# A change to a kernel

A Trainium2 kernel in raw Bass. Each change is traced through the code before it is run; then its result is given, and at the end why.

## The inputs

From the reference program:

~~~python
kernel_name = 'mk_xattn_ffn_d1_seqx_r4_2b2fab'
~~~

The reference program's inputs, by name, type and shape:

~~~text
x: float32 [16, 128, 256]
ctx_1024: float32 [16, 128, 256]
mask_Bx1x1xS2_ik0: int32 [16, 1, 1, 128]
mask_1x1xSxS2_ik0: int32 [1, 1, 128, 128]
L0_xattn_Wq: float32 [256, 256]
L0_xattn_bq: float32 [256]
L0_xattn_Wk: float32 [256, 256]
L0_xattn_bk: float32 [256]
L0_xattn_Wv: float32 [256, 256]
L0_xattn_bv: float32 [256]
L0_ffn_Ws1: float32 [256, 1024]
L0_ffn_bs1: float32 [1024]
L0_ffn_Ws2: float32 [512, 256]
L0_ffn_bs2: float32 [256]
L0_ffn_We1: float32 [12, 256, 1536]
L0_ffn_be1: float32 [12, 1536]
L0_ffn_We2: float32 [12, 768, 256]
L0_ffn_be2: float32 [12, 256]
L0_ffn_Wr: float32 [256, 12]
L0_ffn_br: float32 [12]
~~~

## The kernel

This version passes the check below. Parts that the changes do not touch are left out, as marked.

~~~python
import concourse.bass as bass
from concourse import mybir
P = 128
B, S, D = 16, 128, 256
H, HD = 16, 16
N = B * S
PAIRS = B // 2
E = 12
HR, HS = 3 * D, 2 * D
KC = D // P
TAU = 1.5
EPS = 1e-5
FILL = -1e30
TILES = N // P
SLOTS = (2 * N + (P - 1) * E + (E - 2)) // P
# ... lines 16 to 34 left out
def build(nc, x_d, ctx_d, pad_d, sub_d, wq_d, wk_d, wv_d, bias_d, bst_d, tab_d, ws1_d, ws2_d, w1_d,
# ... lines 36 to 49 left out
    def put(name, shape, dt, where=at):
        t = nc.alloc_sbuf_tensor_at(name, shape, dt, offset=where[0])
        offset_of[name] = where[0]
        where[0] += (size(shape, dt) + 31) // 32 * 32
        return t
# ... lines 55 to 189 left out
    ps_t = nc.alloc_psum_tensor("ps_t", [P, 2, 512], f32)
# ... lines 191 to 196 left out
        return nc.alloc_semaphore(name)
    ident_in, const_in, x_in, x_next_in, x_third_in, x_rest_in, ctx_in, ctx_next_in, wq_in, wk_in, wv_in = map(sem, (
        "ident_in", "const_in", "x_in", "x_next_in", "x_third_in", "x_rest_in", "ctx_in", "ctx_next_in",
        "wq_in", "wk_in", "wv_in"))
    bias_in, mask_in, pad_rest_in, zero_out, shared_in = map(sem, (
        "bias_in", "mask_in", "pad_rest_in", "zero_out", "shared_in"))
    masks_ready, wk_hi, wq_hi, wv_hi, wk_lo, wq_lo, wv_lo = map(sem, (
        "masks_ready", "wk_hi", "wq_hi", "wv_hi", "wk_lo", "wq_lo", "wv_lo"))
    bias_cut_done, bias_ready, cut_ready, c_hi, c_split = map(sem, (
        "bias_cut_done", "bias_ready", "cut_ready", "c_hi", "c_split"))
    scores_ready, shifted, maxed, exp_done, pt_ready, pt_copied, pv_done, normed = map(sem, (
        "scores_ready", "shifted", "maxed", "exp_done", "pt_ready", "pt_copied", "pv_done", "normed"))
    ot_copied, ot_ready = sem("ot_copied"), sem("ot_ready")
    added, idents_ready, setup_ready = sem("added"), sem("idents_ready"), sem("setup_ready")
    router_in = sem("router_in")
    v_ones = sem("v_ones")
    xb_ready, xb_hi, xb_free, ln1_var, ln1_rs, ln2_var, ln2_rs, xn1_ready, xn2_ready, xn2_saved = map(sem, (
        "xb_ready", "xb_hi", "xb_free", "ln1_var", "ln1_rs", "ln2_var", "ln2_rs", "xn1_ready",
        "xn2_ready", "xn2_saved"))
    vstep, nstep, ln1_bn, pstep, pstep2, pconv = map(sem, (
        "vstep", "nstep", "ln1_bn", "pstep", "pstep2", "pconv"))
    zero_ready = sem("zero_ready")
    chosen_ready, ranks_ready, tables_ready, rows_ready, scattered, ex_ready, gap_ready = map(sem, (
        "chosen_ready", "ranks_ready", "tables_ready", "rows_ready", "scattered", "ex_ready", "gap_ready"))
    out_rows_ready = sem("out_rows_ready")
    xt_ready, xt_hi, xt_lo = map(sem, ("xt_ready", "xt_hi", "xt_lo"))
    xrow_in = [sem("xrow_in0"), sem("xrow_in1")]
    y_out = [sem("y_out0"), sem("y_out1")]
    up_ready = [sem(f"up_ready{i}") for i in range(3)]
    up_copied = [sem(f"up_copied{i}") for i in range(3)]
    first_bias_in, up_bias_in = sem("first_bias_in"), sem("up_bias_in")
    gelu_done = [sem(f"gelu_done{i}") for i in range(3)]
    hid_done = [sem(f"hid_done{i}") for i in range(3)]
    ht_ready = [sem(f"ht_ready{i}") for i in range(3)]
    ht_hi = [sem(f"ht_hi{i}") for i in range(3)]
    ht_lo = [sem(f"ht_lo{i}") for i in range(3)]
    y_ready, y_done, shared_bias_in, sel_down_ready = map(sem, (
        "y_ready", "y_done", "shared_bias_in", "sel_down_ready"))
    y_half = sem("y_half")
    xg_ready, xg_hi, xg_lo, chunk_up, gated, hidden, hidden_hi, hidden_lo, down_done, sums_ready, sums_done = map(sem, (
        "xg_ready", "xg_hi", "xg_lo", "chunk_up", "gated", "hidden", "hidden_hi", "hidden_lo",
        "down_done", "sums_ready", "sums_done"))
    raw1_in, raw2_in, conv_hi, converted = map(sem, ("raw1_in", "raw2_in", "conv_hi", "converted"))
    gathered = [sem(f"gathered{t}") for t in range(TILES)]
    combined, stored = sem("combined"), sem("stored")
    HI = ["k", "q", "xT"]
    FIRST = ["xT", "k", "q", "v"]
    HI_FIRST = [s for s in FIRST if s in HI]
    first_bank = [ps_s[:, 0, :], ps_x[:, :], ps_s[:, 1, :], ps_t[:, 1, :]]
    def keys_of(km, a):
        return km[:, a, :, :, :].rearrange("p r b t -> p (r b t)")
    MASK_A, MASK_B = 2, 8
    BATCHES = ((0, 8), (8, 12), (12, 16))
    BATCH_OF = {PAIRS - 2: 0, PAIRS - 1: 1}
    def batch_in(p):
        return BATCH_OF.get(p) if isinstance(p, int) else None
    def order(p, first, last):
        if last:
            return ["r", "l", "n"]
        if first:
            return ["xT", "k", "q", "v", "xT"]
# ... lines 258 to 265 stand in the diff
        if isinstance(p, int) and p in (1, PAIRS - 1):
            return len(FIRST) + 5 if p == 1 else base_of(PAIRS - 2, False) + 8
        return 6 * p + len(FIRST) - 3
    def index_of(s, p, first, last, again=False):
        todo = order(p, first, last)
        return base_of(p, first) + (todo.index(s, todo.index(s) + 1) if again else todo.index(s))
    def bank_of(s, p, first, last, again=False):
        return index_of(s, p if isinstance(p, int) else 0, first, last, again) % 2
    def hi_index(s, p, first, again=False):
        if first:
            return len(HI_FIRST) + (["xT", "k", "q", "xT"].index(s, 1 if again else 0))
        return len(HI_FIRST) + 4 + (p - 1) * 3 + HI.index(s)
    def each_pair(eng, body):
        body(0, 0, True, False)
        body(1, 1, False, False)
        with eng.Fori(0, (PAIRS - 4) // 2) as i:
            body(i * 2 + 2, 0, False, False)
            body(i * 2 + 3, 1, False, False)
        body(PAIRS - 2, 0, False, False)
        body(PAIRS - 1, 1, False, True)
    UNITS = 4 * PAIRS
    PIECES = HR // D
    CHUNKS = HS // P
    FRONT_G = 3
    GROUPS = TILES // 2
    FRONT = 2 * FRONT_G
    BACK_PLACE = E % RING
    def chunk(g, c):
        return CHUNKS * g + c
    def chunk_buf(g, c):
        return chunk(g - FRONT_G if g >= FRONT_G else g, c) % 3
    FILLS, FILL_ROWS = 8, REGIONS * REGION // (8 * P)
    LAST_R = base_of(PAIRS - 1, False)
    PAIR_STEPS_END = base_of(PAIRS - 1, False) + len(order(PAIRS - 1, False, True))
    block = nc.Block()
    with block:
        @block.sync
        def _(sp):
            def load_ctx(pp):
                sp.dma_start(c_raw[:, :, :], ctx_d[:, bass.ds(pp * 256, 256)].rearrange("(c p) n -> p c n", p=P))\
                    .then_inc(ctx_in, 16)
            load_ctx(0)
            sp.dma_start(x_all[:, 0:2 * D].rearrange("p (t d) -> p t d", d=D),
                         x_d[0:2 * P, :].rearrange("(t p) d -> p t d", p=P)).then_inc(x_in, 16)
            sp.dma_start(wq_raw[:, :, :], wq_d.rearrange("(c p) n -> p c n", p=P)).then_inc(wq_in, 16)
            sp.dma_start(const[:, P:], const_d[:, P:]).then_inc(const_in, 16)
            sp.dma_start(sub_b[:, :], sub_d).then_inc(mask_in, 16)
            sp.dma_start(pad_b[:, 0:MASK_A * S], pad_d[0:MASK_A * S].partition_broadcast(P)).then_inc(mask_in, 16)
            sp.dma_start(wv_raw[:, :, :], wv_d.rearrange("(c p) n -> p c n", p=P)).then_inc(wv_in, 16)
            sp.dma_start(bias_raw[:, :], tab_d).then_inc(bias_in, 16)
            sp.dma_start(x_all[:, 2 * D:4 * D].rearrange("p (t d) -> p t d", d=D),
                         x_d[2 * P:4 * P, :].rearrange("(t p) d -> p t d", p=P)).then_inc(x_next_in, 16)
            sp.dma_start(ctx_next[:, :, :], ctx_d[:, 256:512].rearrange("(c p) n -> p c n", p=P)).then_inc(ctx_next_in, 16)
            sp.dma_start(x_all[:, 4 * D:6 * D].rearrange("p (t d) -> p t d", d=D),
                         x_d[4 * P:6 * P, :].rearrange("(t p) d -> p t d", p=P)).then_inc(x_third_in, 16)
            sp.dma_start(pad_b[:, MASK_A * S:], pad_d[MASK_A * S:].partition_broadcast(P)).then_inc(pad_rest_in, 16)
            sp.dma_start(x_all[:, 6 * D:].rearrange("p (t d) -> p t d", d=D),
                         x_d[6 * P:, :].rearrange("(t p) d -> p t d", p=P)).then_inc(x_rest_in, 16)
            sp.dma_start(wr[:, :, :], wr_d.rearrange("(c p) n -> p c n", p=P)).then_inc(router_in, 16)
            sp.dma_start(br[:, :], br_d.partition_broadcast(P)).then_inc(router_in, 16)
            sp.wait_ge(c_split, 1)
# ... lines 327 to 391 left out
        def _(pe):
# ... lines 393 to 398 left out
            def step(s, pp, par, idx, bank, first=False, parts=(0, 1)):
                if not first and 0 in parts:
                    pe.wait_ge(xb_free, idx - 1)
                ps = first_bank[idx] if first else step_bank[bank]
                if s == "xT":
# ... lines 404 to 434 left out
            def router(s, q, idx, bank, router_free=None):
                if s == "r":
                    pe.wait_ge(xb_free, idx - 1)
                    pe.wait_ge(xn2_ready, q + 1)
                    last = transposes(step_bank[bank], xn2p, 2)
                else:
                    pe.wait_ge(xb_free, router_free)
                    for b in range(2):
                        for c in range(KC):
                            last = pe_.matmul(step_bank[bank][:, b * E:(b + 1) * E], xn2T[:, c, b * P:(b + 1) * P],
                                              wr[:, c, :], start=c == 0, stop=c == KC - 1)
                last.then_inc(xb_ready, 1)
# ... lines 447 to 458 left out
            def rank_step(idx, bank, batch):
                pe.wait_ge(xb_free, idx - 1)
                pe.wait_ge(chosen_ready, batch + 1)
                ranks(step_bank[bank], batch).then_inc(xb_ready, 1)
# ... lines 463 to 476 left out
            def prob_transposes(batch, g, bank=0, copied=0):
# ... lines 478 to 480 left out
                for j in range(4):
                    last = pe_.transpose(ps_t[:, bank, j * P:(j + 1) * P], prob[g // 2][:, g % 2, j, :], ident)
                last.then_inc(pt_ready, 1)
            def values(b, par, batch, groups=(0, 1, 2, 3)):
                for g in groups:
                    pe.wait_ge(pt_copied, batch * 4 + g + 1)
                    if g == 0 and not (isinstance(batch, int) and batch == 0):
                        pe.wait_ge(normed, batch)
                    for j in range(4):
                        last = pe_.matmul(ps_o[32 * j:32 * j + VW, g * P:(g + 1) * P], v_sb[par][:, b, 4 * g + j, :],
                                          probT[:, g, j, :], start=True, stop=True)
                    last.then_inc(pv_done, 1)
# ... lines 493 to 497 left out
            SPIN = 1
            def spin(n, out=ps_o[:, 0:D]):
                for _ in range(n):
                    pe_.matmul(out, y_row[:, 0, 0:P], y_row[:, 1, :], start=True, stop=True)
            pe.wait_ge(zero_ready, 1)
            spin(7)
            pe.wait_ge(ident_in, 16)
            for n, s in enumerate(FIRST):
                if s == "k":
                    pe.wait_ge(wk_lo, 1)
                if s == "q":
                    spin(4)
                    pe.wait_ge(wq_lo, 1)
                    pe.wait_ge(xb_free, FIRST.index("xT") + 1)
                if s == "v":
                    pe.wait_ge(wv_lo, 1)
                step(s, 0, 0, n, None, True)
            pe.wait_ge(idents_ready, 1)
            pe.wait_ge(masks_ready, 1)
            pe.wait_ge(v_ones, 2)
            def x_group(g):
                pe.wait_ge(xn2_saved, 16 * (g + 1))
                if g:
                    pe.wait_ge(xg_lo, g)
                if g == FRONT_G:
                    pe.wait_ge(xt_lo, SLOTS)
                for c in range(KC):
                    for b in range(2):
                        a = (2 * g + b) * D + c * P
                        last = pe_.transpose(ps_x[:, (2 * c + b) * P:(2 * c + b + 1) * P], xn2_all[:, a:a + P], ident)
                last.then_inc(xg_ready, 1)
            def last_pair(p, par):
                old, b0 = p * 2 - 1, p * 2
                pe.wait_ge(xb_free, base_of(p, False))
                prob_transposes(old, 0)
                prob_transposes(old, 1, 1, 1)
                prob_transposes(old, 2, 0, 1)
                prob_transposes(old, 3, 1, 1)
                x_group(0)
                values(1, 1 - par, old)
                prob_transposes(b0, 0, 0, 1)
                out_transposes(old)
                scores(p, par, 1)
                prob_transposes(b0, 1, 1, 1)
                prob_transposes(b0, 2, 0, 1)
                prob_transposes(b0, 3, 1, 1)
                pe.wait_ge(xg_lo, 1)
                spin(SPIN, ps_x[:, 0:D])
                values(0, par, b0)
                prob_transposes(b0 + 1, 0, 0, 1)
                out_transposes(b0)
            def pair(p, par, first, last):
                if last:
                    last_pair(p, par)
                    return
                todo = order(p, first, last)
                def put(s, parts=(0, 1), again=False):
                    if s not in todo:
                        return
                    idx, bank = index_of(s, p, first, last, again), bank_of(s, p, first, last, again)
                    if s == "n":
                        rank_step(idx, bank, batch_in(p))
                    elif s in ("r", "l"):
                        router(s, p - 2, idx, bank, index_of("r", p, first, last) + 1)
                    elif s in ("R", "L"):
                        router(s.lower(), p - 1, idx, bank, index_of("R", p, first, last) + 1)
                    else:
                        step(s, p + (2 if s == "xT" and (again or not first) else 1), 1 - par, idx, bank, parts=parts)
                def next_scores():
                    pe.wait_ge(xb_free, index_of("v", p, first, last) + 1)
                    pe.wait_ge(masks_ready, 2 if first else 3)
                    pe.wait_ge(router_in, 32)
                    scores(p + 1, 1 - par, 0)
                if first:
                    pe.wait_ge(xb_free, len(FIRST) - 1)
                    scores(p, par, 0)
                    put("xT")
                    put("k")
                    put("q")
                    scores(p, par, 1)
                else:
                    prev = p * 2 - 1
                    put("r")
# ... lines 581 to 611 stand in the diff
                    put("R")
                    out_transposes(cur)
                    put("L")
            each_pair(pe, pair)
            def weights(place, a, width):
                return ring[:, bass.ds(place, 1), a:a + width].rearrange("p o n -> p (o n)")
            def chunk_ups(g, c, place):
                if c == 0:
                    pe.wait_ge(xg_lo, g + 1)
                if g == FRONT_G and c < PIECES:
                    pe.wait_ge(hid_done[c], SLOTS)
                elif g == FRONT_G:
                    pe.wait_ge(ht_lo[2], SLOTS)
                elif g:
                    pe.wait_ge(hidden, chunk(g, c) - CHUNKS + 1)
                col = (c // 2) * 2 * D + (c % 2) * P
                for half in range(2):
                    n = 0
                    for off, x in ((0, xgh), (0, xgl), (W1S, xgh)):
                        for k in range(KC):
                            last = pe_.matmul(ps_s[:, c, half * D:(half + 1) * D],
                                              weights(place, off + k * 2 * HS + half * D + col, P), x[:, k, :],
                                              start=n == 0, stop=n == 5)
                            n += 1
                last.then_inc(chunk_up, 1)
            def chunk_down(g, c, place):
                b = chunk_buf(g, c)
                pe.wait_ge(hidden_lo, chunk(g, c) + 1)
                if c == 0 and g:
                    pe.wait_ge(sums_done, g)
                if c == 0 and g == FRONT_G:
                    pe.wait_ge(y_done, SLOTS)
                    pe.wait_ge(ht_lo[0], SLOTS)
                a = 2 * W1S + c * 2 * D
                for t in range(2):
                    out = sum_bank[t]
                    pe_.matmul(out, hTh[b][:, t, :], weights(place, a, D), start=c == 0, stop=False)
                    pe_.matmul(out, hTh[b][:, t, :], weights(place, a + D, D), start=False, stop=False)
                    last = pe_.matmul(out, hTl[b][:, t, :], weights(place, a, D), start=False, stop=False)
                last.then_inc(down_done, 1)
                if c == CHUNKS - 1:
                    for t in range(2):
                        last = pe_.matmul(sum_bank[t], sel_s[:, :], bias_tab[:, :],
                                          start=False, stop=True)
                    last.then_inc(sums_ready, 1)
            def up(s, i, place):
                if i == 0:
                    pe.wait_ge(xt_lo, s + 1)
                if isinstance(s, int) and s == 0:
                    pe.wait_ge(hidden, chunk(FRONT_G, 0) - 1)
                else:
                    pe.wait_ge(hid_done[i], s)
                n = 0
                for x, off in ((xTh, 0), (xTh, W1R), (xTl, 0)):
                    for c in range(KC):
                        last = pe_.matmul(ps_s[:, i, :], x[:, c, :], weights(place, off + c * 2 * HR + i * 2 * D, 2 * D),
                                          start=n == 0, stop=n == 5)
                        n += 1
                last.then_inc(up_ready[i], 1)
            def hid_transposes(s, i):
# ... lines 672 to 699 left out
            def last_ranks():
                pe.wait_ge(chosen_ready, len(BATCHES))
                bank = ps_t[:, 1, :]
                t0, t1 = BATCHES[-1]
                ranks(bank, len(BATCHES) - 1)
                out = bank[:, (t1 - t0) * E:(t1 - t0 + 1) * E]
# ... lines 706 to 709 left out
            def tile(s, place, prev, slot_next=None):
# ... lines 711 to 717 left out
                down(s - 1, prev)
# ... lines 719 to 724 left out
            TURN = 10
# ... lines 726 to 731 left out
            router("r", PAIRS - 2, LAST_R, 0)
            values(1, 1, B - 1)
            chunk_ups(0, 1, SH)
            out_transposes(B - 1)
            router("l", PAIRS - 2, LAST_R + 1, 1, LAST_R + 1)
            chunk_ups(0, 2, SH)
            pe.wait_ge(xb_free, LAST_R + 2)
# ... lines 739 to 741 left out
            pe.wait_ge(xb_free, PAIR_STEPS_END)
            router("r", PAIRS - 1, PAIR_STEPS_END, 1)
# ... lines 744 to 746 left out
            router("l", PAIRS - 1, PAIR_STEPS_END + 1, 1, PAIR_STEPS_END + 1)
            chunk_down(0, 2, SH)
            for g in range(1, FRONT_G):
# ... lines 750 to 752 left out
                if g == RANKS_IN:
                    pe.wait_ge(xb_free, PAIR_STEPS_END + 2)
# ... lines 755 to 773 left out
            with pe.Fori(0, turns) as i:
                prev = ring_place(i * TURN)
                for k in range(TURN):
# ... lines 777 to 779 left out
                    tile(s, place, prev, slot_next=(k % 2, i * (TURN // 2) + (k + 2) // 2))
                    prev = place
            prev = ring_place(SLOTS - 3)
            place = ring_place(SLOTS - 2)
            expert_ready(SLOTS - 2)
            tile(SLOTS - 2, place, prev, slot_next=((SLOTS - 1) % 2, (SLOTS - 1) // 2))
            prev = ring_place(SLOTS - 1)
            expert_ready(SLOTS - 1)
            tile(SLOTS - 1, prev, place)
# ... lines 789 to 794 left out
            down(SLOTS - 1, prev)
# ... lines 796 to 812 left out
        def _(sc):
# ... lines 814 to 817 left out
            def step(s, par, idx, bank, first=False):
                ps = first_bank[idx] if first else step_bank[bank]
                sc.wait_ge(xb_ready, idx + 1)
                if s == "xT":
# ... lines 822 to 830 left out
                else:
                    sc.wait_ge(xb_free, idx)
                    act.activation(v_sb[par][:, :, :, 0:HD],
                                   ps[:, :].rearrange("p (b h d) -> p b h d", b=2, h=H), ACT.Identity)\
                        .then_inc(xb_free, 1)
            def prob_copy(batch, g, bank=0):
# ... lines 837 to 839 left out
                act.activation(probT[:, g, :, :], ps_t[:, bank, :].rearrange("p (j t) -> p j t", j=4),
# ... lines 841 to 848 left out
            def router(s, idx, bank):
                if s == "r":
                    ps = step_bank[bank]
                    sc.wait_ge(xb_ready, idx + 1)
                    sc.wait_ge(xb_free, idx)
                    act.activation(xn2T[:, :, :], ps[:, :].rearrange("p (c n) -> p c n", c=KC), ACT.Identity)\
                        .then_inc(xb_free, 1)
# ... lines 856 to 886 left out
            def pair(p, par, first, last):
# ... lines 888 to 891 left out
                def put(s, again=False):
                    if s not in todo:
                        return
                    idx, bank = index_of(s, p, first, last, again), bank_of(s, p, first, last, again)
                    if s in ("r", "R"):
                        router("r", idx, bank)
                    else:
                        step(s, 1 - par, idx, bank)
                if first:
                    put("xT")
# ... lines 902 to 905 left out
                else:
                    prev = p * 2 - 1
                    put("r")
                    prob_copy(prev, 0)
                    prob_copy(prev, 1)
                    put("k")
                    prob_copy(prev, 2)
                    prob_copy(prev, 3)
                    exp(p * 4, 0)
                    put("q")
                    out_copy(prev)
                    exp(p * 4 + 1, 1)
                cur = p * 2
                prob_copy(cur, 0)
                prob_copy(cur, 1)
                put("v")
                prob_copy(cur, 2)
                prob_copy(cur, 3)
                if first:
                    sc.wait_ge(masks_ready, 2)
                out_copy(cur)
                put("xT", first)
                exp(p * 4 + 2, 2)
                exp(p * 4 + 3, 3)
                put("R")
# ... lines 931 to 992 left out
            router("r", LAST_R, 0)
# ... lines 994 to 1001 left out
            router("r", PAIR_STEPS_END, 1)
# ... lines 1003 to 1044 left out
        def _(ve):
            own_steps = [0]
            def chain(ins):
                own_steps[0] += 1
                ins.then_inc(vstep, 1)
                ve.wait_ge(vstep, own_steps[0])
            def ln1_stats(pp):
                for b in range(2):
                    vec.bn_stats(bn1[:, b, :], x_all[:, bass.ds((pp * 2 + b) * D, D)]).then_inc(ln1_bn, 1)
                ve.wait_ge(ln1_bn, pp * 2 + 2)
                if not (isinstance(pp, int) and pp == 0):
                    ve.wait_ge(xn1_ready, pp)
                vec.memset(tick[:, :], 0.0)
                for b in range(2):
                    last = vec.bn_aggr(mv1[:, b, :], bn1[:, b, :])
                last.then_inc(ln1_var, 1)
            vec.memset(half[:, :], -0.5)
            vec.memset(eps[:, :], EPS).then_inc(setup_ready, 1)
            vec.memset(y_row[:, :], 0.0).then_inc(zero_ready, 1)
            for par in range(2):
                vec.memset(v_sb[par][:, :, :, HD + 1:VW], 0.0)
                vec.memset(v_sb[par][:, :, :, HD:HD + 1], 1.0).then_inc(v_ones, 1)
            vec.memset(ones_b[:, :], 1.0)
            def tables():
                ve.wait_ge(const_in, 16)
                for t, row, n in ((sel_v, V_ROW, P), (sel_s, SHARED_ROW, P), (sel_k, K_ROW, 256), (sel_q, Q_ROW, 256)):
                    vec.tensor_scalar(t[:, :], const[0:P, C_ROW:C_ROW + 1].broadcast_to([P, n]), float(row), None,
                                      ALU.is_equal)
                ve.wait_ge(bias_in, 16)
                vec.tensor_scalar(bias_cut[:, :], bias_raw[:, :], const[0:P, C_LOB:C_LOB + 1], None, ALU.mult)\
                    .then_inc(bias_cut_done, 1)
                ve.wait_ge(bias_cut_done, 1)
                vec.tensor_tensor(bias_tab[:, :], bias_raw[:, :], bias_cut[:, :].bitcast(f32), ALU.subtract)\
                    .then_inc(bias_ready, 1)
            ve.wait_ge(x_in, 16)
            ln1_stats(0)
            ve.wait_ge(wk_hi, 1)
            vec.tensor_tensor(wkl[:, :, :], wk_raw[:, :, :], wkh[:, :, :].bitcast(f32), ALU.subtract).then_inc(wk_lo, 1)
            ve.wait_ge(wq_hi, 1)
            vec.tensor_tensor(wql[:, :, :], wq_raw[:, :, :], wqh[:, :, :].bitcast(f32), ALU.subtract).then_inc(wq_lo, 1)
            ve.wait_ge(ln1_rs, 1)
            for b in range(2):
                last = vec.tensor_scalar(xn1[:, b, :], x_all[:, b * D:(b + 1) * D], mv1[:, b, 0:1], rs1[:, b:b + 1],
                                         ALU.subtract, ALU.mult)
            last.then_inc(xn1_ready, 1)
            tables()
            def step(s, par, idx, hi_idx, bank, first=False):
                ps = first_bank[idx] if first else step_bank[bank]
                ve.wait_ge(xb_hi, hi_idx + 1)
                if s == "xT":
                    vec.tensor_tensor(xTl1[:, :, :], ps[:, :].rearrange("p (c n) -> p c n", c=KC),
                                      xTh1[:, :, :].bitcast(f32), ALU.subtract).then_inc(xb_free, 1)
                elif s == "q":
                    vec.tensor_tensor(q_lo[par][:, :, :], ps[:, :].rearrange("p (r n) -> p r n", r=2),
                                      q_hi[par][:, :, :].bitcast(f32), ALU.subtract).then_inc(xb_free, 1)
                else:
                    for a, col in ((0, C_EVEN), (1, C_ODD)):
                        last = vec.scalar_tensor_tensor(keys_of(km_lo[par], a), ps[:, :], const[:, col:col + 1],
                                                        keys_of(km_hi[par], a).bitcast(f32), ALU.mult, ALU.subtract)
                    last.then_inc(xb_free, 1)
            def router(s, q, idx, bank):
# ... lines 1106 to 1111 stand in the diff
            def mask_part(b0, b1):
                vec.scalar_tensor_tensor(mask_b[:, b0:b1, :], pad_b[:, b0 * S:b1 * S].rearrange("p (b t) -> p b t", t=S), 0.0,
                                         cut_s[:, :].rearrange("p (o t) -> p o t", o=1).broadcast_to([P, b1 - b0, S]),
                                         ALU.is_equal, ALU.max).then_inc(masks_ready, 1)
            def first_masks():
                ve.wait_ge(mask_in, 32)
                vec.tensor_scalar(cut_s[:, :], sub_b[:, :], 0.0, None, ALU.is_equal).then_inc(cut_ready, 1)
                ve.wait_ge(cut_ready, 1)
                mask_part(0, MASK_A)
            for n, s in enumerate(FIRST):
                if s == "v":
                    break
                if s == "k":
                    ve.wait_ge(x_next_in, 16)
                    ln1_stats(1)
                if s == "q":
                    first_masks()
                step(s, 0, n, HI_FIRST.index(s), None, True)
            def group_scores(n):
                u = n % 2
                return ps_s[:, :, u * 256:(u + 1) * 256].rearrange("p j (a t) -> p j a t", a=2)
            def softmax_max(U, n, batch):
                ve.wait_ge(scores_ready, batch + 1)
                if not (isinstance(U, int) and U == 0):
                    ve.wait_ge(shifted, U)
                vec.tensor_reduce(nmax[:, :, :], group_scores(n), AX.X, ALU.max, negate=True).then_inc(maxed, 1)
            def softmax_add(U, n):
                src = group_scores(n)
                ve.wait_ge(maxed, U + 1)
                if not (isinstance(U, int) and U < 2):
                    ve.wait_ge(pt_ready, 2 * (U - 1))
                vec.tensor_tensor(prob[n % 2][:, :, :, :].rearrange("p a j t -> p j a t"), src,
                                  nmax[:, :, :].rearrange("p j (a o) -> p j a o", o=1).broadcast_to([P, 4, 2, P]), ALU.add)\
                    .then_inc(shifted, 1)
            def softmax_shift(U, n, batch, between=None):
                softmax_max(U, n, batch)
                if between:
                    between()
                softmax_add(U, n)
            def norm(p, b):
                ve.wait_ge(ot_ready, p * 2 + b + 1)
                o = ps_o[:, :].rearrange("p (h d) -> p h d", d=VW)
                vec.reciprocal(rden[:, :], o[:, :, HD]).then_inc(nstep, 1)
                ve.wait_ge(nstep, (p * 2 + b) * 2 + 1)
                vec.tensor_tensor(att[:, :].rearrange("p (h d) -> p h d", d=HD), o[:, :, 0:HD],
                                  rden[:, :].rearrange("p (h o) -> p h o", o=1).broadcast_to([P, H, HD]), ALU.mult)\
                    .then_inc(normed, 1)
            def residual(p, b):
                ve.wait_ge(normed, p * 2 + b + 1)
                xs = x_all[:, bass.ds((p * 2 + b) * D, D)]
                vec.tensor_tensor(xs, xs, att[:, :], ALU.add).then_inc(added, 1)
                ve.wait_ge(added, p * 2 + b + 1)
                vec.memset(tick[:, :], 0.0)
                vec.bn_stats(bn2[:, b, :], xs).then_inc(nstep, 1)
                if b == 1:
                    ve.wait_ge(nstep, (p * 2 + b) * 2 + 2)
                    vec.memset(tick[:, :], 0.0)
                    for i in range(2):
                        last = vec.bn_aggr(mv2[:, i, :], bn2[:, i, :])
                    last.then_inc(ln2_var, 1)
# ... lines 1172 to 1212 left out
                choose_best(k, batch)
                choose_one(k, batch)
            def positions(ps, batch):
                t0, t1 = BATCHES[batch]
                return vec.tensor_tensor(pos[:, t0:t1, :], ps[:, 0:(t1 - t0) * E].rearrange("p (t e) -> p t e", e=E),
                                         region.broadcast_to([P, t1 - t0, E]), ALU.add)
            def row_number(k, batch):
                t0, t1 = BATCHES[batch]
                pick = (pick1, pick2)[k]
                chain(vec.tensor_tensor(eq[:, t0:t1, :], pos[:, t0:t1, :], pick[:, t0:t1, :], ALU.mult))
                chain(vec.tensor_reduce(best[:, t0:t1], eq[:, t0:t1, :], AX.X, ALU.add))
                last = vec.tensor_copy(idx_top[:, k, t0:t1], best[:, t0:t1])
                if k == 0:
                    chain(last)
                else:
                    last.then_inc(rows_ready, 1)
            def row_numbers(batch):
                row_number(0, batch)
                row_number(1, batch)
            def rank_step(idx, bank, batch):
                ve.wait_ge(xb_ready, idx + 1)
                ve.wait_ge(xb_free, idx)
                positions(step_bank[bank], batch).then_inc(xb_free, 1)
            def x_group_lo(g):
                ve.wait_ge(xg_hi, g + 1)
                vec.tensor_tensor(xgl[:, :, :], ps_x[:, :].rearrange("p (c n) -> p c n", c=KC),
                                  xgh[:, :, :].bitcast(f32), ALU.subtract).then_inc(xg_lo, 1)
            def last_pair(p):
                softmax_add(p * 4, 0)
                softmax_shift(p * 4 + 1, 1, p * 2)
                norm(p - 1, 1)
                residual(p - 1, 1)
                x_group_lo(0)
                softmax_shift(p * 4 + 2, 2, p * 2 + 1)
                softmax_shift(p * 4 + 3, 3, p * 2 + 1)
            def pair(p, par, first, last):
                if last:
                    last_pair(p)
                    return
                todo = order(p, first, last)
                def put(s, again=False):
                    if s not in todo:
                        return
                    idx, bank = index_of(s, p, first, last, again), bank_of(s, p, first, last, again)
                    if s == "n":
                        rank_step(idx, bank, batch_in(p))
                    elif s in ("l", "L"):
                        router("l", p - (2 if s == "l" else 1), idx, bank)
                    else:
                        step(s, 1 - par, idx, hi_index(s, p, first, again), bank)
                if first:
                    softmax_shift(p * 4, 0, p * 2, lambda: put("xT"))
                    softmax_shift(p * 4 + 1, 1, p * 2)
                    put("k")
                    put("q")
                    ve.wait_ge(x_third_in, 16)
                    ln1_stats(2)
                    ve.wait_ge(pad_rest_in, 16)
                    mask_part(MASK_A, MASK_B)
                    softmax_max(p * 4 + 2, 2, p * 2 + 1)
# ... lines 1273 to 1279 stand in the diff
                    softmax_add(p * 4 + 1, 1)
                    if isinstance(p, int) and p == 1:
                        ve.wait_ge(x_rest_in, 16)
                        ve.wait_ge(router_in, 32)
                        mask_part(MASK_B, B)
                    if isinstance(p, int) and p == PAIRS - 2:
                        choose(0, 0)
                    else:
                        ln1_stats(p + 2)
                    put("q")
                    softmax_max(p * 4 + 2, 2, p * 2 + 1)
                    norm(p - 1, 1)
                if isinstance(p, int) and p == PAIRS - 2:
                    choose(1, 0)
                softmax_add(p * 4 + 2, 2)
                if not first:
                    residual(p - 1, 1)
                softmax_max(p * 4 + 3, 3, p * 2 + 1)
# ... lines 1298 to 1303 stand in the diff
                    ve.wait_ge(xb_free, index_of("n", p, first, last) + 1)
                    row_numbers(0)
                softmax_max(p * 4 + 4, 0, p * 2 + 2)
                if "L" in todo:
                    norm(p, 0)
                    residual(p, 0)
                    put("L")
            each_pair(ve, pair)
            wide = [P, SLOTS, E - 1]
            def over_tiles(a):
                return a.rearrange("p (o e) -> p o e", o=1).broadcast_to(wide)
            LAST = len(BATCHES) - 1
            def out_places():
                shape = [P, TILES, E]
                chain(vec.tensor_tensor(pos[:, :, :], pos[:, :, :],
                                        base_e[:, :].rearrange("p (o e) -> p o e", o=1).broadcast_to(shape), ALU.add))
            def out_rows(k):
                pick = (pick1, pick2)[k]
                chain(vec.tensor_tensor(eq[:, :, :], pos[:, :, :], pick[:, :, :], ALU.mult))
                chain(vec.tensor_reduce(best[:, :], eq[:, :, :], AX.X, ALU.add))
                last = vec.tensor_copy(idx_out[:, k, :], best[:, :])
                if k == 0:
                    chain(last)
                else:
                    last.then_inc(out_rows_ready, 1)
            def last_positions():
                ve.wait_ge(ranks_ready, 1)
                t0, t1 = BATCHES[LAST]
                bank = ps_t[:, 1, :]
                positions(bank, LAST)
                chain(vec.tensor_scalar(cnt_i[:, :], bank[:, (t1 - t0) * E:(t1 - t0 + 1) * E], float(P - 1), None, ALU.add))
            def tile_counts():
                vec.memset(ones_e[:, :], 1.0)
                chain(vec.tensor_scalar(cnt_s[:, :], cnt_i[:, :], 7, None, ALU.logical_shift_right))
                chain(vec.tensor_scalar(tiles_e[:, :], cnt_s[:, :], 1.0, None, ALU.max))
                chain(vec.tensor_tensor_scan(cum_e[:, :], ones_e[:, :], tiles_e[:, :], 0.0, ALU.mult, ALU.add))
            def slot_experts():
                vec.tensor_copy(tab_cum[:, :], cum_e[:, :])
                chain(vec.tensor_tensor(past[:, :, :],
                                        const[:, C_SLOT:C_SLOT + SLOTS].rearrange("p (s o) -> p s o", o=1).broadcast_to(wide),
                                        over_tiles(cum_e[:, 0:E - 1]), ALU.is_ge))
                chain(vec.tensor_reduce(slot_e[:, :], past[:, :, :], AX.X, ALU.add))
            def slot_places():
                chain(vec.tensor_tensor(past2[:, :, :], past[:, :, :], over_tiles(const[:, C_STEP:C_STEP + E - 1]), ALU.mult))
                chain(vec.tensor_reduce(slot_r[:, :], past2[:, :, :], AX.X, ALU.add))
            def slot_starts():
                chain(vec.tensor_tensor(past2[:, :, :], past[:, :, :], over_tiles(tiles_e[:, 0:E - 1]), ALU.mult))
                chain(vec.tensor_reduce(slot_f[:, :], past2[:, :, :], AX.X, ALU.add))
            def tile_tables():
                chain(vec.scalar_tensor_tensor(slot_f[:, :], slot_f[:, :], -1.0, const[:, C_SLOT:C_SLOT + SLOTS],
                                               ALU.mult, ALU.add))
                chain(vec.scalar_tensor_tensor(slot_f[:, :], slot_e[:, :], float(REGION // P), slot_f[:, :],
                                               ALU.mult, ALU.add))
                vec.tensor_scalar(tab_row[:, :], slot_f[:, :], float(P), None, ALU.mult)
                chain(vec.tensor_copy(tab_ring[:, :], slot_r[:, :]))
                chain(vec.tensor_tensor(base_e[:, :], cum_e[:, :], tiles_e[:, :], ALU.subtract))
                chain(vec.scalar_tensor_tensor(base_e[:, :], base_e[:, :], float(P), const[:, C_REGION:C_REGION + E],
                                               ALU.mult, ALU.subtract))
                vec.tensor_scalar(tab_need[:, :], slot_e[:, :], 2.0, None, ALU.add)
                vec.tensor_scalar(sel_ind[:, :], slot_e[0:P, :], const[0:P, C_ROW:C_ROW + 1], None,
                                  ALU.is_equal).then_inc(tables_ready, 1)
# ... lines 1365 to 1438 left out
            router("l", PAIRS - 2, LAST_R + 1, 1)
# ... lines 1440 to 1442 left out
            ve.wait_ge(xb_free, LAST_R + 3)
# ... lines 1444 to 1451 left out
            router("l", PAIRS - 1, PAIR_STEPS_END + 1, 1)
            ve.wait_ge(xb_free, PAIR_STEPS_END + 2)
# ... lines 1454 to 1551 left out
        def _(gp):
# ... lines 1553 to 1581 left out
            def split_ctx(q):
# ... lines 1583 to 1587 left out
                if q >= 2:
                    gp.wait_ge(xb_free, index_of("v", q - 3, q == 3, False) + 1 if q > 2 else FIRST.index("v") + 1)
# ... lines 1590 to 1593 left out
            def normalise_x(q):
                rstd(ln1_var, ln1_rs, mv1, ve1, rs1, q, pstep)
                gp.wait_ge(ln1_rs, q + 1)
                if q:
                    gp.wait_ge(xb_ready, first_step("xT", q - 1) + 1)
# ... lines 1599 to 1602 left out
            def first_step(s, q):
                if q == 0:
                    return FIRST.index(s)
                if s == "xT":
                    return index_of(s, max(q - 2, 0), q <= 2, False, q == 2)
                return index_of(s, q - 1, q == 1, False)
# ... lines 1609 to 1674 left out
            gp.wait_ge(xb_free, base_of(PAIRS - 1, False))
# ... lines 1676 to 1716 left out
            gp.wait_ge(xb_free, PAIR_STEPS_END + 2)
# ... lines 1718 to 1803 left out
~~~

## The check

Each version is built for the chip and then run in the instruction-level simulator with its race detector on. The run must end, and the outputs must be finite and agree with the reference within bounds. A version can fail by a data race, a semaphore race, a deadlock, NaN or inf, wrong values, a read of memory that it has not written, or a refusal by the build. The simulator fills memory that was never written with NaN and refuses most reads of bytes that still belong to an earlier tile. The race detector takes semaphore waits and drains, with what follows from them, as order. Queue order serves between TensorE's matmuls and transposes, except in the row-tile case below; on another engine it does not order a compute instruction's write after an earlier compute instruction's read, whatever the distance. It also counts as data races, when nothing orders them, two engines on one PSUM bank and 32-partition quadrant, reads included; two matmuls from different row tiles of one tiling mode into one bank and quadrant; and two Pool instructions in which different Q7 cores both read or both write the same 16 partitions, the cores being counted from each operand's start partition. A wait on an engine's compute instruction covers its earlier compute instructions. Most reads of SBUF or PSUM bytes last written under another tensor's name are refused, padding included.

## Change 1, to the kernel above

~~~diff
--- before.py
+++ after.py
@@ -258,8 +258,8 @@
         if isinstance(p, int) and p == 1:
             return ["k", "q", "v", "xT"]
         if isinstance(p, int) and p == PAIRS - 2:
-            return ["r", "l", "k", "q", "v", "n", "R", "L"]
-        return ["r", "l", "k", "q", "v", "xT"]
+            return ["r", "k", "q", "v", "l", "n", "R", "L"]
+        return ["r", "k", "q", "v", "l", "xT"]
     def base_of(p, first):
         if first:
             return len(FIRST)
@@ -581,31 +581,25 @@
                     out_transposes(prev - 1)
                     prob_transposes(prev, 0)
                     put("k", (0,))
-                    put("l")
                     prob_transposes(prev, 1)
-                    values(1, 1 - par, prev, (0,))
                     put("k", (1,))
                     prob_transposes(prev, 2)
-                    values(1, 1 - par, prev, (1,))
                     put("q", (0,))
                     prob_transposes(prev, 3)
-                    values(1, 1 - par, prev, (2,))
                     put("q", (1,))
-                    values(1, 1 - par, prev, (3,))
+                    values(1, 1 - par, prev)
                     scores(p, par, 1)
                     out_transposes(prev)
                 cur = p * 2
                 prob_transposes(cur, 0)
                 put("v", (0,))
                 prob_transposes(cur, 1)
-                values(0, par, cur, (0,))
                 put("v", (1,))
                 prob_transposes(cur, 2)
-                values(0, par, cur, (1,))
+                put("l")
+                put("xT", again=first)
                 prob_transposes(cur, 3)
-                values(0, par, cur, (2,))
-                put("xT", again=first)
-                values(0, par, cur, (3,))
+                values(0, par, cur)
                 put("n")
                 next_scores()
                 if "R" in todo:
@@ -1106,6 +1100,7 @@
                 ps = step_bank[bank]
                 if s == "l":
                     ve.wait_ge(xb_ready, idx + 1)
+                    ve.wait_ge(xb_free, idx)
                     vec.tensor_tensor(logits[:, bass.ds(q * 2, 2), :], ps[:, 0:2 * E].rearrange("p (t e) -> p t e", e=E),
                                       br[:, :].rearrange("p (o e) -> p o e", o=1).broadcast_to([P, 2, E]), ALU.add)\
                         .then_inc(xb_free, 1)
@@ -1273,7 +1268,6 @@
                 else:
                     norm(p - 1, 0)
                     residual(p - 1, 0)
-                    put("l")
                     softmax_add(p * 4, 0)
                     softmax_max(p * 4 + 1, 1, p * 2)
                     put("k")
@@ -1298,6 +1292,7 @@
                 softmax_add(p * 4 + 3, 3)
                 if not first:
                     ln2_apply(p - 1)
+                put("l")
                 put("xT", first)
                 if isinstance(p, int) and p == PAIRS - 2:
                     put("n")
~~~

### Trace

1. The diff, hunk by hunk.
 - `order`: `l` moves from offset 1 to offset 4, in the general list and in the one for PAIRS-2 = 6. So `k`, `q`, `v` drop one index each, and the parities that choose `step_bank` change with them.
 - PE `pair`: `put("l")` moves from after the first half of `k` to after `prob_transposes(cur, 2)`, and `put("xT")` now precedes `prob_transposes(cur, 3)`. The split `values` calls for `prev` and `cur` become one call each, at the end.
 - VectorE `router`: `ve.wait_ge(xb_free, idx)` is added for `l`.
 - VectorE `pair`, hunk 4: `put("l")` is removed from before `softmax_add(p * 4, 0)`.
 - VectorE `pair`, hunk 5: `put("l")` is added after `ln2_apply` and before `put("xT")`.

2. Indices. FIRST has 4 entries, so `base_of` gives 9 for p=1 and 6p+1 after that. Pair 1 (`k,q,v,xT`) uses 9..12. Pair 2 has base 13: r13, k14, q15, v16, l17, xT18. Pair 3 has base 19 and pair 5 base 31. Pair 6 has base 37: r37, k38, q39, v40, l41, n42, R43, L44. Pair 7 starts at `base_of(6)+8` = 45. The totals are unchanged. For a register p, `bank_of` uses p=0 with base 1: r1, k0, q1, v0, l1, xT0. These parities agree with pair 2's real indices, so the bank choice is consistent.

3. Are the increments of `xb_free` still ordered once `k` directly follows `r`? ScalarE's `r` increments it to 14 in pair 2. VectorE's `k` waits on `xb_hi`, which comes from ScalarE's later `k` instruction, and a wait on an engine's compute instruction covers its earlier compute instructions. VectorE's `q` follows `k` on the same engine. ScalarE's `v` has `sc.wait_ge(xb_free, idx)`, which is 16. VectorE's `l` now has `ve.wait_ge(xb_free, idx)`, which is 17. Then `xT` or `n` follows on VectorE. The new wait closes this count.

4. Do `logits` arrive in time for `choose(0, 0)` at p=6? Batch 0 covers tiles 0..7. The `l` of pair 5 has q=3 and writes tiles 6 and 7, in the pair before. Pair 6's `l` writes tiles 8 and 9. Order holds.

5. Is `xn2T` overwritten before the later `l` reads it? The next ScalarE writer is `R` in pair 6, or `r` of the next pair. It waits `xb_ready` at idx+1, from a TensorE instruction issued after `l`. TensorE matmuls complete in program order, so `l` has finished by then.

6. PSUM reuse for ordinary steps: `step` does `pe.wait_ge(xb_free, idx - 1)`. In pair 2, `k` at 14 waits 13, so index 12 in its bank is released. `q` at 15 waits 14, releasing `r`. `v` at 16 waits 15, releasing `k`. `xT` at 18 waits 17, releasing `v`. All four are covered.

7. PSUM reuse for `l` itself: `router` for `l` has only `pe.wait_ge(xb_free, router_free)`, and the call passes `index_of("r", p, first, last) + 1`, which is 14 in pair 2. Index 17 has bank 1, the same as `q` at 15. The last reader of that bank is VectorE's
 `vec.tensor_tensor(q_lo[par]..., ps[:, :]..., ...).then_inc(xb_free, 1)`,
 which raises `xb_free` to 16. Formerly `l` was at r+1 and waited r+1, which covered the step two before it. Now it is at r+4 and still waits r+1, while r+3 is needed.

8. Does something else on TensorE cover that read before `l`? The nearest earlier step is `put("v", (0,))`, which waits for 15, so only `k` is proved released. The second half of `v` skips the wait, because 0 is not in `parts`.

9. Does the removed early `values` matter? It was `values(0, par, cur, (0,))`, whose g=0 waits `normed` at batch = 2p, 4 in pair 2. That value comes from VectorE's `norm(p - 1, 1)`, which follows `put("q")` and would have covered the q read. In the new text the whole `values(0, par, cur)` comes after `put("l")`, so this cover is gone. `values(1, 1 - par, prev)` waits only `normed` >= 2p-1, from `norm(p - 1, 0)`, before VectorE's `q`.

10. Do probabilities give the order? `prob_transposes(cur, 0..2)` needs units 4p and 4p+1. VectorE issues `softmax_add(p * 4 + 1, 1)` before `put("q")`, so `exp` of unit 4p+1 does not cover q's read. ScalarE's `v` does wait for q's release, but its `prob_copy(cur, 0)` and `prob_copy(cur, 1)` precede `put("v")`. Transpose (cur,2) through the single bank 0 needs the copy of (cur,1), not of (cur,2). The exact waits at lines 478-480 are left out; by data flow nothing there needs VectorE's q. Lines 404-434 (the inner waits of `step`) and the bodies of `scores` and `out_transposes` are not shown either. Scores of batch 2p+1 need the score bank freed by units up to 4p+1, again before `put("q")`. ScalarE's q copy proves only the high half, not the VectorE subtraction.

11. A possible schedule in pair 2: `k` is released, `xb_free` = 15, VectorE is in `ln1_stats(4)` or in the q subtraction. TensorE passes `v` and reaches `l` with 14 already met. It writes columns 0..23 of the bank in all quadrants while `q_lo` reads all 512 columns. The Trainium skill's PSUM page says a TensorE write against a VectorE read in one bank and quadrant is a collision and may return wrong data. The loop trips (pairs 2..5) and pair 6 (l41 against q39, wait 38) repeat it.

12. Could the new order deadlock? TensorE `xT` needs 17, that is `v` by ScalarE, whose inputs and copies are earlier on TensorE. VectorE's `softmax_add(p*4+3, 3)` waits `pt_ready` 8p+4, which needs (cur,3) after `xT`; `xT` does not wait for `l`'s release. VectorE then reaches `l`. No cycle appears in the printed lines; the Pool side of `xn1` is partly left out.

13. Weighing: indices, `logits` and `xn2T` hold. The fault is the under-waited `l` write, from pair 2 on, against VectorE's read of `q`. A happens-before detector flags it whether or not timing overlaps. The forecast is a data race on a PSUM bank; the remaining doubt is a left-out TensorE wait that happens to cover it.

Verdict before the run: it fails with a data race (chance of passing: 10 in 100).

### Result

The version failed with a data race.

~~~text
PsumBankConflict: PSUM bank conflict (core 0): PE WRITE(ps_t) and the earlier DVE READ(ps_t) both use PSUM bank 5, partitions 0-31, and nothing orders them: the earlier instruction is DVE instruction #103 and engine PE is only synchronized with DVE instructions through #97.
Prior Instruction I-6079 : DVE TensorTensor wait:S[xb_hi]>=R[DVE_tmp_6076] out=[dt.float32r@q_lo1_121_set:[[512, 128], [1, 512]]] in=[dt.float32@ps_t_set+512:[[1024, 128], [1, 512]], dt.float32@q_hi1_119_set:[[512, 128], [1, 512]]] op=AluOpType.subtract  update:S[xb_free]++1
Current Instruction I-1086 :  PE Matmult wait:S[xb_free]>=R[PE_tmp_946] out=[dt.float32@ps_t_set+512:[[1024, 128], [1, 12]]] in=[dt.float32@wr_59_set:[[24, 128], [1, 12]], dt.float32@xn2T_142_set:[[512, 128], [1, 128]]] start_tensor_calc=True stop_tensor_calc=False tile_size=(128, 128) tile_position=(0, 0) 
~~~

## Trying a fix

Step 7 found this fault. The PE Matmult is the first `l` product, written to `ps_t` bank 1 (PSUM bank 5); the DVE read, making `q_lo1`, is `q` two indices earlier. PE knows DVE only through #97, not #103. `l` needs `idx - 1`.

~~~diff
--- before.py
+++ after.py
@@ -559,5 +559,5 @@
                         rank_step(idx, bank, batch_in(p))
                     elif s in ("r", "l"):
-                        router(s, p - 2, idx, bank, index_of("r", p, first, last) + 1)
+                        router(s, p - 2, idx, bank, idx - 1)
                     elif s in ("R", "L"):
                         router(s.lower(), p - 1, idx, bank, index_of("R", p, first, last) + 1)
~~~

At `l` the wait becomes 16 in pair 2 and 40 in pair 6, which releases `q` and includes the copy to `xn2T`. The later order stays. VectorE's `q` needs only transposes already issued, and `xT` waits for still more, so no cycle is visible. `L` directly follows `R` and keeps its wait. A second fault behind the first, in left-out waits for `logits` or on the Pool side, is the remaining risk. Chance of passing: 84 in 100.

The patched version passed the check.

The run confirms that `idx - 1` orders every bank use that the check saw; the patched version was not run on a chip. It cures the fault and gives up only `l` starting before `q` is released. "`xT` waits for still more" does not apply to pair 6: its list has no `xT`; there `n` follows `l` and waits for 41. "Only transposes" is false: `q` also waits on `xb_hi`, behind a product issued before `l`.

## Why change 1 failed

The rule that decides is that two engines on one PSUM bank and quadrant must be ordered; it comes from the check and the Trainium skill's PSUM page. Before the change `l` stood at r+1 and waited for r+1, its own index, which released everything through `r`. By that page an actual overlap raises `PSUM_COLLISION` on the chip and can corrupt the read. Whether this kernel's timing overlaps there is not run.

The trace in hindsight. The forecast was right. Step 7 decided it, and steps 8 and 9 showed that neither `v`'s wait nor the moved `values` gives cover. Step 10 rested partly on left-out lines (the inner waits of `step`, `scores`, `out_transposes` and `prob_transposes`); the message settles that doubt, since no wait among them ordered the read. Step 12's finding of no cycle agrees with the patched version, which keeps the new order and passed. The trace named no second fault, and the run showed none.

To carry over. When a step moves within a rotation of PSUM banks, check that its own release wait, or another wait that orders it, covers the last reader of its new bank, especially where the wait is tied to another step's index instead of its own.
